# A change to a kernel

A Trainium2 kernel in raw Bass. Each change is traced through the code before it is run; then its result is given, and at the end why.

## The inputs

From the reference program:

~~~python
kernel_name = 'mk_sandwich_d2_jaxref_r4_273b7a'
~~~

The reference program's inputs, by name, type and shape:

~~~text
L0_attn_x: float32 [8, 512, 256]
L0_attn_qkv_w: float32 [256, 768]
L0_attn_qkv_b: float32 [768]
L0_attn_rq_w: float32 [256, 64]
L0_attn_rq_b: float32 [64]
L0_attn_rkv_w: float32 [256, 128]
L0_attn_rkv_b: float32 [128]
L0_attn_rout_w: float32 [64, 256]
L0_attn_rout_b: float32 [256]
L0_attn_out_w: float32 [256, 256]
L0_attn_out_b: float32 [256]
L0_attn_gl_w: float32 [16, 1]
L0_attn_gr_w: float32 [16, 1]
L0_ffn_W1: float32 [1024, 256]
L0_ffn_b1: float32 [1024]
L0_ffn_W2: float32 [256, 1024]
L0_ffn_b2: float32 [256]
L1_attn_W_r: float32 [256, 256]
L1_attn_W_k: float32 [256, 256]
L1_attn_W_v: float32 [256, 256]
L1_attn_W_w: float32 [256, 256]
L1_attn_W_o: float32 [256, 256]
L1_attn_u: float32 [16, 16]
L1_attn_tm_r: float32 [256]
L1_attn_tm_k: float32 [256]
L1_attn_tm_v: float32 [256]
L1_attn_tm_w: float32 [256]
L1_attn_ln_w: float32 [16]
L1_attn_ln_b: float32 [16]
L1_ffn_input_ids: int32 [2, 128]
L1_ffn_gate_w: float32 [16, 256]
L1_ffn_gate_b: float32 [16]
L1_ffn_w13: float32 [16, 256, 256]
L1_ffn_w2: float32 [16, 256, 128]
L1_ffn_w13_s: float32 [256, 256]
L1_ffn_w2_s: float32 [256, 128]
~~~

## The kernel

This version passes the check below. Parts that the changes do not touch are left out, as marked.

~~~python
from contextlib import ExitStack
import concourse.bass as bass
from concourse import mybir
F32 = mybir.dt.float32
F32R = mybir.dt.float32r
BF16 = mybir.dt.bfloat16
ALU = mybir.AluOpType
ACT = mybir.ActivationFunctionType
X = mybir.AxisListType.X
P = 128
B, S, D = 8, 512, 256
NT, NK = S // P, D // P
H, HD = 16, 16
LH, LD, NLAT = 4, 64, 64
CHUNK = S // NLAT
FF = 1024
NF = FF // P
# ... lines 18 to 36 left out
EARLY = 6
# ... lines 38 to 45 left out
PER = dict(
    x_in=16, var=4, rstd=4, normed=2 * NT, turned=2 * NK, evened=2 * NK, x_free=1, a_final=1, own_a=30,
# ... lines 48 to 98 left out
def program(nc, t, out):
# ... lines 100 to 103 left out
    with ExitStack() as ctx:
        before = ctx.enter_context(nc.sbuf_tensor("before", [P, NE], F32))
        rows_out = [ctx.enter_context(nc.semaphore(f"rows_out{i}")) for i in range(2)]
        y_stored = [ctx.enter_context(nc.semaphore(f"y_stored{i}")) for i in range(2)]
        x_stored = ctx.enter_context(nc.semaphore("x_stored"))
        mid_token_layers(nc, t, x3, x_rows, y_shared, before, rows_out, y_stored, x_stored)
        expert_layer(nc, t, x3, x_rows, y_rows, y_shared, before, rows_out, y_stored, x_stored, out)
class Own:
    def __init__(self, eng, sem, per):
        self.eng, self.sem, self.per, self.n, self.base = eng, sem, per, 0, 0
    def start(self, b):
        self.base, self.n = b * self.per, 0
    def link(self, ins, tick=None):
        self.n += 1
        ins.then_inc(self.sem, 1)
        self.eng.wait_ge(self.sem, self.base + self.n)
        if tick is not None:
            self.eng.memset(tick, 0.0)
    def end(self):
        assert self.n == self.per, f"{self.n} links in a batch, not {self.per}"
def mid_token_layers(nc, t, x3, x_rows, y_shared, before, rows_out, y_stored, x_stored):
    with ExitStack() as ctx:
        def sb(name, shape, dt=F32):
            return ctx.enter_context(nc.sbuf_tensor(name, shape, dt))
        score_banks = [ctx.enter_context(nc.psum_tensor(f"bank_s{i}", [P, 2, 512], F32)) for i in range(2)]
# ... lines 129 to 134 stand in the diff
        setup_own = ctx.enter_context(nc.semaphore("setup_own"))
        s_zero = ctx.enter_context(nc.semaphore("s_zero"))
        act_own = ctx.enter_context(nc.semaphore("act_own"))
        e_loaded = ctx.enter_context(nc.semaphore("e_loaded"))
        e_const = ctx.enter_context(nc.semaphore("e_const"))
        e_x_in = [ctx.enter_context(nc.semaphore(f"e_x_in{i}")) for i in range(2)]
        ident = sb("ident", [P, P])
        ident_b = sb("ident_b", [P, P], BF16)
        blockones = sb("blockones", [P, P])
        sel_sum = sb("sel_sum", [P, 4, 32])
        headones = sb("headones", [P, P])
        sel_v = sb("sel_v", [P, HD, P], F32R)
        parmask = sb("parmask", [P, 2])
        lhmask = sb("lhmask", [LD, LH])
# ... lines 149 to 152 left out
        wqkv = sb("wqkv", [P, NK, 3 * D])
        qkb = sb("qkb", [P, 4])
        kb_par = sb("kb_par", [P, 2, 2])
        wrq = sb("wrq", [P, NK, LD])
        rqb = sb("rqb", [LD, 1])
        wrkv = sb("wrkv", [P, NK, 2 * LD])
        rkb = sb("rkb", [LD, 1])
        rvb = sb("rvb", [LD, LD])
        wrout = sb("wrout", [LD, D])
        wout = sb("wout", [P, NK, D])
        vb = sb("vb", [P, D])
        routb = sb("routb", [P, D])
        outb = sb("outb", [P, D])
        glr = sb("glr", [P, 2, HD])
        w1t = sb("w1t", [P, NK, FF], F32R)
        w2t = sb("w2t", [P, NF, D], F32R)
        b1 = sb("b1", [P, NF])
        b2 = sb("b2", [P, NK])
        wrk = sb("wrk", [P, 5, NK, D])
        tm = sb("tm", [P, 4, NK])
        u_c = sb("u_c", [P, NK])
        lnwb = sb("lnwb", [P, 2])
        mhalf = sb("mhalf", [P, 64])
        tick = sb("tick", [P, 1])[:]
        x_new = sb("x_new", [P, NT, D])
        x_tok = sb("x_tok", [P, NT, D])
        xT = sb("xT", [P, NK, S])
# ... lines 180 to 186 left out
        kT = sb("kT", [P, 2, 2, S])
        work = sb("work", [P, 12, S])
# ... lines 189 to 193 left out
        small = sb("small", [P, 6, 64])
        pt = sb("pt", [P, 2, 2, 512])
        probs = sb("probs", [P, 2, 2, 512])
        v_tok = sb("v_tok", [P, NT, H, 32])
# ... lines 198 to 201 left out
        r_xT = sb("r_xT", [P, NK, S + 2])
        r_work = sb("r_work", [P, 12, S])
        r_small = sb("r_small", [P, 5, 64])
        v_hi = sb("v_hi", [P, NK, S], F32R)
        v_lo = sb("v_lo", [P, NK, S], F32R)
        kvb = sb("kvb", [P, 2, S])
        s_buf = sb("s_buf", [P, 2, S + 2])
        p_buf = sb("p_buf", [P, 4, S])
        ones = s_buf[:, 0, 0:P]
# ... lines 211 to 214 left out
        A0, A1, A2, A3, A4, R0, R1, R2 = bank
# ... lines 216 to 246 left out
        RB = (R0, R1, R2)
        def row_of(n):
            return 4 * (n % 4) + n % HD // 4
        def p_slot(n):
            i = n % 8
# ... lines 252 to 312 stand in the diff
                store(b - 1)
            store(B - 2)
            def load_early_x(b):
                sp.wait_ge(x_stored, 16 * (b + 1))
                sp.dma_start(e_x[b % 2], rows(x3[b:b + 1])).then_inc(e_x_in[b % 2], 16)
            def store_shared(b):
                sp.wait_ge(sem["fy_sb"], after("fy_sb", 2 * b + 2))
                sp.dma_start(rows(y_shared[b:b + 1]), e_y[b % 2]).then_inc(y_stored[b % 2], 16)
# ... lines 321 to 323 left out
            sp.dma_start(e_ones, t["c_ones"]).then_inc(e_loaded, 16)
            sp.dma_start(e_tri, t["c_wmask"][:, 0:P]).then_inc(e_loaded, 16)
            sp.dma_start(e_gate_w, t["gate_w"].rearrange("(k p) n -> p k n", p=P)).then_inc(e_loaded, 16)
            sp.dma_start(e_gate_b, t["gate_b"].partition_broadcast(P)).then_inc(e_loaded, 16)
# ... lines 328 to 331 left out
                    sp.wait_ge(sem["normed"], after("normed", b + 1))
                    load_early_x(b + 2)
                store_shared(b)
            store(B - 1)
# ... lines 336 to 376 stand in the diff
                own.link(ins, tick)
                for i in range(NT):
                    ins = V.bn_aggr(mv[:, side, i, :], st[:, side, i, :])
                own.link(ins)
# ... lines 381 to 383 left out
            def normalize(side, dst, src, name):
                for i in range(NT):
                    ins = V.tensor_scalar(as_tiles(dst)[:, i, :], src(i), mv[:, side, i, 0:1], rstd[:, side, i:i + 1],
                                          ALU.subtract, ALU.mult)
# ... lines 388 to 390 left out
            def attention_ffn(b):
                own = Own(ve, sem["own_a"], PER["own_a"])
                own.start(b)
                ve.wait_ge(sem["x_in"], at(b, "x_in", 16))
# ... lines 395 to 402 left out
                def v_out(i, src):
                    ve.wait_ge(sem["v_ps"], at(b, "v_ps", i + 1))
                    V.tensor_tensor(v_tok[:, 2 * i:2 * i + 2, :, 0:HD], src[:].rearrange("p (a h d) -> p a h d", a=2, d=HD),
                                    bc(vb[:].rearrange("p (h d) -> p h d", d=HD).unsqueeze(1), P, 2, H, HD), ALU.add).then_inc(sem["v_sb"], 1)
# ... lines 407 to 412 left out
                V.tensor_tensor(rv_sb[:], A4[0:NLAT, NLAT:NLAT + LD], rvb[:], ALU.add).then_inc(sem["rk_sb"], 1)
# ... lines 414 to 430 left out
                V.tensor_tensor(work[:, 4, 0:256].rearrange("p (a d) -> p a d", d=16), A4[:, 0:256].rearrange("p (a d) -> p a d", d=16),
                                bc(small[:, 3, 0:16].unsqueeze(2), P, 16, 16), ALU.mult).then_inc(sem["lat_normed"], 1)
# ... lines 433 to 440 left out
                def local_out(c):
# ... lines 442 to 444 left out
                    own.link(V.reciprocal(r, o[:, :, :, HD]))
                    own.link(V.tensor_tensor(r, r, row_loc[:, :, 4 * c:4 * c + 4], ALU.mult))
                    V.tensor_tensor(as_tiles(work[:, 0:2, :])[:, :, 64 * c:64 * c + 64].rearrange("p i (h d) -> p i h d", d=HD), o[:, :, :, 0:HD],
                                    bc(r.unsqueeze(3), P, NT, 4, HD), ALU.mult).then_inc(sem["loc"], 1)
                rem = work[:, 6:8, :]
                ve.wait_ge(sem["remote_ps"], at(b, "remote_ps", 1))
                for i, src in enumerate((A2, A3)):
                    ins = V.tensor_tensor(rem[:, i, :].rearrange("p (a d) -> p a d", a=2), src[:].rearrange("p (a d) -> p a d", a=2),
                                          bc(routb[:].unsqueeze(1), P, 2, D), ALU.add)
# ... lines 454 to 456 left out
                yield "scores0"
                for n in range(N_LOC + 2):
                    if n > NT and n % NT == 1:
                        yield f"turn_o{n // NT - 1}"
# ... lines 461 to 466 stand in the diff
                own.link(V.tensor_tensor(heads(c1), heads(loc), bc(glr[:, 0, :].unsqueeze(1), P, 64, HD), ALU.mult))
                ve.wait_ge(sem["remote_gr"], at(b, "remote_gr", 1))
                own.link(V.tensor_tensor(c1, c1, work[:, 10:12, :], ALU.add))
                V.tensor_reduce(small[:, 4, :], heads(c1), X, ALU.add).then_inc(sem["gate_z"], 1)
                yield "gate"
                ve.wait_ge(sem["gate_e"], at(b, "gate_e", 1))
                own.link(V.tensor_scalar(small[:, 5, :], small[:, 5, :], 1.0, None, ALU.add))
                own.link(V.reciprocal(small[:, 5, :], small[:, 5, :]))
                ve.wait_ge(sem["diff"], at(b, "diff", 1))
                own.link(V.tensor_tensor(heads(c1), heads(work[:, 4:6, :]), bc(small[:, 5, :].unsqueeze(2), P, 64, HD), ALU.mult))
# ... lines 477 to 480 left out
                for i, src in enumerate((A2, A3)):
                    ins = V.tensor_tensor(yt[:, 2 * i:2 * i + 2, :], src[:].rearrange("p (a d) -> p a d", a=2),
                                          bc(outb[:].unsqueeze(1), P, 2, D), ALU.add)
# ... lines 484 to 489 left out
                V.tensor_tensor(x_tok[:], x_new[:], as_tiles(xn), ALU.add).then_inc(sem["x_free"], 1)
# ... lines 491 to 512 left out
                V.tensor_tensor(x_tok[:], x_tok[:], as_tiles(xn), ALU.add).then_inc(sem["a_final"], 1)
                own.end()
                yield "resid2"
            def rwkv_head(b):
                own = Own(ve, sem["own_b"], PER["own_b"])
# ... lines 518 to 542 left out
                V.tensor_tensor(r_work[:, 10:12, :], rf, ek, ALU.mult).then_inc(sem["rb"], 1)
# ... lines 544 to 550 left out
                def kv(n):
# ... lines 552 to 554 left out
                    V.tensor_tensor(kvb[:, n % 2, :], kf[:, n // HD, :], RB[n % 2][:], ALU.mult).then_inc(sem["kv"], 1)
# ... lines 556 to 574 left out
            def rwkv_tail(b):
                own = Own(ve, sem["own_c"], PER["own_c"])
# ... lines 577 to 605 left out
                V.tensor_tensor(heads(on), heads(od), bc(r_small[:, 4, :].unsqueeze(2), P, 64, HD), ALU.mult).then_inc(sem["o_norm"], 1)
                yield "o_norm"
                ve.wait_ge(sem["o_aff"], at(b, "o_aff", 2))
                V.tensor_tensor(r_work[:, 6:8, :], r_work[:, 4:6, :], rf, ALU.mult).then_inc(sem["y_in"], 1)
# ... lines 610 to 618 left out
            def expert_rows():
                own = Own(ve, sem["own_a"], PER["own_a"])
# ... lines 621 to 629 left out
                for b in range(EARLY):
# ... lines 631 to 646 left out
                    if b == 0:
                        ve.wait_ge(sem["q_sb"], after("q_sb", 1))
                        V.tensor_tensor(e_w_lo, e_w_raw, e_w_hi.bitcast(F32), ALU.subtract).then_inc(sem["k_sb"], 1)
                    yield "turn"
                    for k in range(NK):
                        ve.wait_ge(sem["evened"], after("evened", NK * b + k + 1))
                        V.tensor_tensor(e_xl[:, k, :], e_xf[:, k, :], e_xh[:, k, :].bitcast(F32), ALU.subtract).then_inc(sem["f_lo"], 1)
# ... lines 654 to 692 left out
                    ve.wait_ge(sem["g_hi"], after("g_hi", b + 1))
                    V.tensor_tensor(e_hl, e_hf, e_hh.bitcast(F32), ALU.subtract).then_inc(sem["f_y"], 1)
                    yield "down"
                yield from STEPS_ROWS[:8]
            batches_woven(ve, ORDER["vector"], ORDER_END["vector"], attention_ffn, rwkv_head, rwkv_tail, expert_rows)
# ... lines 698 to 706 stand in the diff
                G.tensor_tensor(rstd[:, side], vare[:, side], mhalf[:, 0:NT], ALU.pow).then_inc(sem[r], 1)
            def attention_ffn(b):
                for name in STEPS_A:
                    if name == "norm1":
                        root(b, 0, 1)
                    if name == "scores0":
                        gp.wait_ge(sem["remote"], at(b, "remote", 1))
# ... lines 714 to 719 stand in the diff
                        root(b, 0, 2)
                    if name == "norm2":
                        root(b, 0, 3)
                    if name == "ffn_tok":
                        root(b, 0, 4)
                    yield name
            def rwkv_head(b):
                rf = r_work[:, 8:10, :]
                for name in STEPS_HEAD:
                    if name == "rnorm":
                        root(b, 1, 1)
                    if name == "scan0":
                        gp.wait_ge(s_zero, 1)
                        gp.wait_ge(sem["r_f"], at(b, "r_f", 2))
                    n = int(name[4:]) if name.startswith("scan") else -1
                    if 0 <= n < N_SCAN:
                        gp.wait_ge(sem["state"], at(b, "state", n + 1))
                        if n >= 8:
                            gp.wait_ge(sem["summed"], at(b, "summed", n // 4 - 1))
                        G.tensor_tensor(p_slot(n), s_buf[:, n % 2, 0:S], rf[:, n // HD, :], ALU.mult).then_inc(sem["rs"], 1)
# ... lines 740 to 745 left out
            def expert_rows():
                gp.wait_ge(sem["a_final"], B)
                G.iota(e_y_row, [[TOPK * P, NT], [0, NE]], base=-1, channel_multiplier=TOPK, allow_small_or_imprecise_dtypes=True)
                G.iota(e_first, [[0, NT], [REGION, NE]], base=1, channel_multiplier=0, allow_small_or_imprecise_dtypes=True).then_inc(e_const, 1)
                def put(b, n):
                    for i, k in ((n // 2, n % 2 * 2), (n // 2, n % 2 * 2 + 1)):
                        G.indirect_dma_start(x_rows, bass.IndirectOffsetOnAxis(e_slot[:, b % 2, i, k:k + 1], 0), e_xr[b % 2][:, i, :], None
                                             ).then_inc(rows_out[b % 2], 16)
                for b in range(EARLY + 1):
                    for n, name in enumerate(STEPS_ROWS[:8]):
                        if n == 0 and b < EARLY:
                            gp.wait_ge(sem["var"], after("var", b + 1))
                            G.tensor_tensor(rstd[:, 0], vare[:, 0], mhalf[:, 0:NT], ALU.pow).then_inc(sem["rstd"], 1)
                        if b:
                            if n == 0:
                                gp.wait_ge(sem["loc"], after("loc", 2 * b))
                            put(b - 1, n)
                        yield name
            batches_woven(gp, ORDER["gpsimd"], ORDER_END["gpsimd"], attention_ffn, rwkv_head, rwkv_tail, expert_rows)
# ... lines 765 to 770 stand in the diff
                for k, src in enumerate((A0, A1)):
                    sc.wait_ge(sem["turned"], at(b, "turned", k + 1))
                    A(xT[:, k, :], src[:], ACT.Copy).then_inc(sem["evened"], 1)
                yield "turn1"
                for i, src in enumerate((A2, A3)):
                    sc.wait_ge(sem["q_ps"], at(b, "q_ps", i + 1))
                    A(qT[:, i, :], src[:], ACT.Identity, bias=qkb[:, i:i + 1]).then_inc(sem["q_sb"], 1)
                yield "q"
                for i, src in enumerate((A0, A1)):
                    sc.wait_ge(sem["k_ps"], at(b, "k_ps", i + 1))
                    for par in range(2):
                        A(kT[:, i, par, :], src[:], ACT.Identity, bias=kb_par[:, par, i:i + 1], scale=parmask[:, par:par + 1]).then_inc(sem["k_sb"], 1)
                yield "k"
                sc.wait_ge(sem["rq_ps"], at(b, "rq_ps", 1))
                A(work[0:LD, 5, :], A3[0:LD, :], ACT.Identity, bias=rqb[:, 0:1]).then_inc(sem["rq_sb"], 1)
                yield "v"
                for i in range(2):
                    sc.wait_ge(sem["lat_sub"], at(b, "lat_sub", i + 1))
                    A(work[:, 2 + i, :], work[:, i, :], ACT.Exp, scale=0.25).then_inc(sem["lat_exp"], 1)
                yield "lat_scores"
                for half in range(2):
                    for c, src in enumerate((A2, A3)):
                        i = 2 * half + c
                        sc.wait_ge(sem["lat_turned"], at(b, "lat_turned", i + 1))
                        A(work[0:NLAT, 8 + i, :], src[0:NLAT, :], ACT.Copy).then_inc(sem["lat_probs"], 1)
# ... lines 796 to 806 left out
                A(work[0:LD, 5, :], A0[0:LD, :], ACT.Copy).then_inc(sem["lat_nt_sb"], 1)
# ... lines 808 to 824 left out
                A(small[:, 5, :], small[:, 4, :], ACT.Exp, scale=-1.0).then_inc(sem["gate_e"], 1)
                yield "gate"
                for k, src in enumerate((A0, A1)):
                    sc.wait_ge(sem["mixed_t"], at(b, "mixed_t", k + 1))
                    A(work[:, 8 + k, :], src[:], ACT.Copy).then_inc(sem["mixed_sb"], 1)
# ... lines 830 to 837 left out
                for f in range(NF + 2):
                    if f < NF:
# ... lines 840 to 847 left out
                        A(g_hi[:, f % 2, :], work[:, f % 2, :], ACT.Copy).then_inc(sem["g_hi"], 1)
                    yield f"ffn{f}"
                sc.wait_ge(sem["f_y"], at(b, "f_y", NF))
                for k, src in enumerate((A3, A4)):
                    A(work[:, 2 + k, :], src[:], ACT.Identity, bias=b2[:, k:k + 1]).then_inc(sem["fy_sb"], 1)
# ... lines 853 to 855 left out
            def rwkv_head(b):
# ... lines 857 to 860 left out
                A(x_b[:], x_tok[:], ACT.Copy).then_inc(sem["x_kept"], 1)
                yield "rnorm"
                for k in range(NK):
                    sc.wait_ge(sem["r_turned"], at(b, "r_turned", k + 1))
                    A(r_xT[:, k, 1:S + 1], RB[k][:], ACT.Copy).then_inc(sem["r_xt"], 1)
# ... lines 866 to 875 left out
                for g in range(2):
                    A(kf[:, g, :], RB[(4 + g) % 3][:], ACT.Copy)
                    A(ek[:, g, :], RB[(4 + g) % 3][:], ACT.Exp, bias=u_c[:, g:g + 1]).then_inc(sem["k_f"], 1)
# ... lines 879 to 891 left out
            def rwkv_tail(b):
                for name in STEPS_TAIL:
                    if name == "o_tok":
                        sc.wait_ge(sem["o_diff"], at(b, "o_diff", 1))
                        A(r_work[:, 6:8, :], r_work[:, 4:6, :], ACT.Square).then_inc(sem["o_sq"], 1)
                    if name == "o_back":
                        sc.wait_ge(sem["o_back"], at(b, "o_back", 1))
                        for g, src in enumerate((R2, R0)):
                            A(r_work[:, 4 + g, :], src[:], ACT.Identity, bias=lnwb[:, 1:2], scale=lnwb[:, 0:1]).then_inc(sem["o_aff"], 1)
# ... lines 901 to 927 left out
                        A(e_y[b % 2][:, 2 * j:2 * j + 2, :], src[:].rearrange("p (a d) -> p a d", d=D), ACT.Copy).then_inc(sem["fy_sb"], 1)
                    yield "down"
                yield from STEPS_ROWS[:8]
            batches_woven(sc, ORDER["scalar"], ORDER_END["scalar"], attention_ffn, rwkv_head, rwkv_tail, expert_rows)
# ... lines 932 to 942 stand in the diff
                    T.matmul(dst[:], ident_b[:], wmask[:].rearrange("p a m -> p (a m)"), start=True, stop=True)
            def turn(b, name, n, out_name, dst, src):
                for k in range(NK):
                    for i in range(NT):
                        if k == 0:
                            pe.wait_ge(sem[name], at(b, name, NT * n + i + 1))
                        ins = T.transpose(dst[k][:, i * P:(i + 1) * P], as_tiles(src)[:, i, k * P:(k + 1) * P], ident[:])
                    ins.then_inc(sem[out_name], 1)
            def project(dst, w, src, cols=P):
                for k in range(NK):
                    ins = T.matmul(dst, w[:, k, :], src[:, k, :], start=k == 0, stop=k == NK - 1)
                return ins
            def to_tokens(dst, src, w):
                for i in range(NT):
                    for k in range(NK):
                        ins = T.matmul(dst[i // 2][:, (i % 2) * D:(i % 2) * D + D], src[:, k, i * P:(i + 1) * P],
                                       w[:, k, :], start=k == 0, stop=k == NK - 1)
                return ins
            def attention_ffn(b):
# ... lines 962 to 976 left out
                for i, dst in enumerate((A2, A3)):
                    project(dst[:], wqkv[:, :, i * P:(i + 1) * P], xT[:]).then_inc(sem["q_ps"], 1)
                yield "q"
                for i, dst in enumerate((A0, A1)):
                    project(dst[:], wqkv[:, :, D + i * P:D + (i + 1) * P], xT[:]).then_inc(sem["k_ps"], 1)
# ... lines 982 to 991 left out
                project(A3[0:LD, :], wrq[:], xT[:]).then_inc(sem["rq_ps"], 1)
# ... lines 993 to 995 left out
                project(A4[0:NLAT, NLAT:NLAT + LD], poolx[:, 1], wrkv[:, :, LD:2 * LD]).then_inc(sem["rkv_ps"], 1)
# ... lines 997 to 1075 left out
                for n in range(N_LOC + 2):
# ... lines 1077 to 1081 left out
                    if n < N_LOC:
                        for x in range(2):
                            pe.wait_ge(sem["probs"], at(b, "probs", 2 * n + x + 1))
                            for c in range(2 if n % NT == 0 else 4):
                                ins = T.transpose(score_banks[n % 2][:, x, c * P:(c + 1) * P], probs[:, n % 2, x, c * P:(c + 1) * P], ident[:])
# ... lines 1087 to 1092 stand in the diff
                repeat(A2, 6)
                pe.wait_ge(sem["gate_z"], at(b, "gate_z", 1))
                repeat(A2, 4)
                pe.wait_ge(sem["gate_e"], at(b, "gate_e", 1))
                repeat(A2, 8)
                pe.wait_ge(sem["mixed"], at(b, "mixed", 1))
                for k, dst in enumerate((A0, A1)):
                    for i in range(NT):
                        c = (i % 2) * D + k * P
                        ins = T.transpose(dst[:, i * P:(i + 1) * P], work[:, 2 + i // 2, c:c + P], ident[:])
# ... lines 1103 to 1105 left out
                to_tokens((A2, A3), work[:, 8:10, :], wout[:]).then_inc(sem["out_ps"], 1)
# ... lines 1107 to 1121 left out
                def up(f):
                    if f >= 3:
                        pe.wait_ge(sem["g_hi"], at(b, "g_hi", f - 2))
                    for k in range(NK):
                        for c, part in enumerate((hiT, loT)):
                            ins = T.matmul(bank[f % 3][:], w1t[:, k, f * P:(f + 1) * P], part[:, k, :],
                                           start=k == 0 and c == 0, stop=k == NK - 1 and c == 1)
                    ins.then_inc(sem["h_ps"], 1)
                def down(f):
                    pe.wait_ge(sem["g_lo"], at(b, "g_lo", f + 1))
                    for k, dst in enumerate((A3, A4)):
                        for c, part in enumerate((g_hi[:, f % 2, :], g_lo[:, f % 2, :])):
                            ins = T.matmul(dst[:], w2t[:, f, k * P:(k + 1) * P], part, start=f == 0 and c == 0,
                                           stop=f == NF - 1 and c == 1)
# ... lines 1136 to 1141 stand in the diff
                    if f >= 2:
                        down(f - 2)
                    yield f"ffn{f}"
                yield "ffn_y"
                repeat(A2, 4)
                pe.wait_ge(sem["fy_sb"], at(b, "fy_sb", 2))
                for i in range(NT):
                    for k in range(NK):
                        ins = T.transpose((A0, A1)[i // 2][:, (i % 2) * D + k * P:(i % 2) * D + (k + 1) * P],
                                          work[:, 2 + k, i * P:(i + 1) * P], ident[:])
# ... lines 1152 to 1154 left out
            def rwkv_head(b):
                yield "rnorm"
                turn(b, "r_normed", 0, "r_turned", (R0, R1), r_xn)
# ... lines 1158 to 1190 left out
                def spread_v(n):
# ... lines 1192 to 1195 left out
                    T.matmul(RB[n % 2][:], sel_v[:, j, :], v_lo[:, g, :], start=False, stop=True).then_inc(sem["v_bc"], 1)
# ... lines 1197 to 1215 left out
            def rwkv_tail(b):
# ... lines 1217 to 1237 left out
                to_tokens((R1, R2), r_work[:, 6:8, :], wrk[:, 4]).then_inc(sem["w_ps"], 1)
# ... lines 1239 to 1293 left out
def expert_layer(nc, t, x3, x_rows, y_rows, y_shared, before, rows_out, y_stored, x_stored, out):
    with ExitStack() as ctx:
        def sb(name, shape, dt=F32):
            return ctx.enter_context(nc.sbuf_tensor(name, shape, dt))
        def semaphores(name, n):
            return [ctx.enter_context(nc.semaphore(f"m_{name}{i}")) for i in range(n)]
        bank = [ctx.enter_context(nc.psum_tensor(f"mbank{i}", [P, 512], F32)) for i in range(8)]
        sem = {n: ctx.enter_context(nc.semaphore("m_" + n)) for n in (*PER2, *PER4)}
        loaded = ctx.enter_context(nc.semaphore("m_loaded"))
# ... lines 1303 to 1305 left out
        x_in = semaphores("x_in", 2)
        w_split = ctx.enter_context(nc.semaphore("m_w_split"))
        w_hi_made = ctx.enter_context(nc.semaphore("m_w_hi_made"))
        const_ready = ctx.enter_context(nc.semaphore("m_const_ready"))
        rows_empty = ctx.enter_context(nc.semaphore("m_rows_empty"))
        own_done = ctx.enter_context(nc.semaphore("m_own_done"))
        list_ready = ctx.enter_context(nc.semaphore("m_list_ready"))
        NX = NE + 1
        ident = sb("m_ident", [P, P])
        ones = sb("m_ones", [P, P])
# ... lines 1316 to 1318 left out
        mhalf = sb("m_mhalf", [P, NT])
# ... lines 1320 to 1354 left out
        x_tok = [x_all[:, b] for b in range(EARLY, B)]
# ... lines 1356 to 1397 left out
        def bc(ap, *shape):
            return ap.broadcast_to(shape)
        N_LOAD = 6
        EXPERTS = [NE] + list(range(NE))
        rows = lambda ap: ap.rearrange("o (t p) d -> p (o t) d", p=P)
# ... lines 1403 to 1409 left out
        def _(sp):
            def load_late_x(b):
                if EARLY + b == B - 1:
                    sp.wait_ge(x_stored, 16 * B)
                sp.dma_start(x_tok[b], rows(x3[EARLY + b:EARLY + b + 1])).then_inc(x_in[b], 16)
            if LATE > 1:
                load_late_x(0)
            sp.dma_start(ident[:], t["c_ident"]).then_inc(loaded, 16)
            sp.dma_start(ones[:], t["c_ones"]).then_inc(loaded, 16)
            sp.dma_start(tri[:], t["c_wmask"][:, 0:P]).then_inc(loaded, 16)
            sp.dma_start(gate_w[:], t["gate_w"].rearrange("(k p) n -> p k n", p=P)).then_inc(loaded, 16)
            sp.dma_start(gate_b[:], t["gate_b"].partition_broadcast(P)).then_inc(loaded, 16)
            sp.dma_start(mhalf[:], t["c_mhalf"][:, 0:NT]).then_inc(loaded, 16)
# ... lines 1423 to 1450 left out
            for g in range(1, N_GROUPS):
                if g <= EARLY:
                    sp.dma_start(x_all[:, g - 1], rows(x3[g - 1:g])).then_inc(x_in[0], 16)
                if g == 1:
                    sp.wait_ge(w_split, NX)
                if g <= n_ahead:
                    sp.dma_start(y_sh[g - 1], rows(y_shared[g - 1:g])).then_inc(x_in[0], 16)
# ... lines 1458 to 1468 left out
            for b in range(n_ahead, EARLY):
                sp.dma_start(y_sh[b], rows(y_shared[b:b + 1])).then_inc(x_in[1], 16)
# ... lines 1471 to 1475 left out
            for b in range(B):
                sp.wait_ge(sem["x_final"], b + 1)
                sp.dma_start(rows(out[b:b + 1]), x_all[:, b]).then_inc(sem["x_out"], 16)
            sp.wait_ge(sem["x_out"], B * 16)
        @block.vector
        def _(ve):
            V = nc.vector
            own = Own(ve, own_done, 0)
            def start_stats(b):
                ve.wait_ge(x_in[b % 2], 16 * (b // 2 + 1))
# ... lines 1486 to 1493 left out
            ve.wait_ge(loaded, 16 * N_LOAD)
# ... lines 1495 to 1503 left out
            V.tensor_scalar(tri[:], tri[:], 0.0, None, ALU.max).then_inc(const_ready, 1)
            def weights_low(n):
                ve.wait_ge(w_hi_made, n + 1)
                c = EXPERTS[n] * WE
                V.tensor_tensor(w_lo[:, c:c + WE], w_raw[:, n % W_RING, :], w_hi[:, c:c + WE].bitcast(F32), ALU.subtract).then_inc(w_split, 1)
# ... lines 1509 to 1515 left out
            def x_low(b, k):
                ve.wait_ge(sem["x_f"], at(b, "x_f", k + 1))
                V.tensor_tensor(xl[:, k, :], xf[:, k, :], xh[:, k, :].bitcast(F32), ALU.subtract).then_inc(sem["x_lo"], 1)
# ... lines 1519 to 1550 left out
            def hidden(b):
                ve.wait_ge(sem["silu"], at(b, "silu", 1))
                ve.wait_ge(sem["gate_up_ps"], at(b, "gate_up_ps", 2))
                V.tensor_tensor(hf, sg, bank[1][:], ALU.mult).then_inc(sem["h_f"], 1)
            def low(b):
                ve.wait_ge(sem["h_hi"], at(b, "h_hi", 1))
                V.tensor_tensor(hl[:], hf, hh[:].bitcast(F32), ALU.subtract).then_inc(sem["h_lo"], 1)
            ve.wait_ge(const_ready, 2)
# ... lines 1559 to 1576 left out
            V.memset(said[:, 2:3], 0.0).then_inc(const_ready, 1)
# ... lines 1578 to 1592 left out
            V.memset(said[:, 3:4], 0.0).then_inc(const_ready, 1)
# ... lines 1594 to 1603 left out
            def low_h(s):
                ve.wait_ge(sem["h_hi"], at(LATE, "h_hi", 0) + s + 1)
                V.tensor_tensor(s_hl[:, s % SLOTS, :], h_ps[s % SLOTS], s_hh[:, s % SLOTS, :].bitcast(F32), ALU.subtract).then_inc(sem["h_lo"], 1)
            def low_x(s):
                ve.wait_ge(sem["x_f"], at(LATE, "x_f", 0) + s + 1)
                V.tensor_tensor(s_xl[:, s % SLOTS, :], x_ps[s % SLOTS], s_xh[:, s % SLOTS, :].bitcast(F32), ALU.subtract).then_inc(sem["x_lo"], 1)
# ... lines 1610 to 1638 left out
            def end_sum(b):
# ... lines 1640 to 1642 left out
                if b == 0:
                    ve.wait_ge(x_in[0], 16 * (len(range(0, LATE, 2)) + EARLY + n_ahead))
                if b == n_ahead:
                    ve.wait_ge(x_in[1], 16 * (len(range(1, LATE, 2)) + EARLY - n_ahead))
# ... lines 1647 to 1672 left out
        def _(gp):
            G = nc.gpsimd
            gp.wait_ge(loaded, 16 * N_LOAD)
# ... lines 1676 to 1678 left out
            G.iota(steps[:], [[0, NE], [P, 32]], base=0, channel_multiplier=0, allow_small_or_imprecise_dtypes=True).then_inc(const_ready, 1)
# ... lines 1680 to 1953 left out
    own = k < i
# ... lines 1955 to 1968 left out
def kernel(**inputs):
# ... lines 1970 to 1992 left out
    t["lnwb"] = np.stack([np.tile(a["L1_attn_ln_w"], 8), np.tile(a["L1_attn_ln_b"], 8)], 1)
# ... lines 1994 to 2006 left out
~~~

## The check

Each version is built for the chip and then run in the instruction-level simulator with its race detector on. The run must end, and the outputs must be finite and agree with the reference within bounds. A version can fail by a data race, a semaphore race, a deadlock, NaN or inf, wrong values, a read of memory that it has not written, or a refusal by the build. The simulator fills memory that was never written with NaN and refuses most reads of bytes that still belong to an earlier tile.

## Change 1, to the kernel above

~~~diff
--- before.py
+++ after.py
@@ -129,6 +129,7 @@
         bank = [score_banks[i // 2][:, i % 2, :] for i in range(4)] + [ctx.enter_context(nc.psum_tensor(f"bank{i}", [P, 512], F32)) for i in range(4, 8)]
         sem = {n: ctx.enter_context(nc.semaphore(n)) for n in PER if n != "x_out"}
         loaded = ctx.enter_context(nc.semaphore("loaded"))
+        late_loaded = ctx.enter_context(nc.semaphore("late_loaded"))
         const_ready = ctx.enter_context(nc.semaphore("const_ready"))
         tern_sum = ctx.enter_context(nc.semaphore("tern_sum"))
         tern_tot = ctx.enter_context(nc.semaphore("tern_tot"))
@@ -252,61 +253,51 @@
             return p_buf[:, i, :] if i < 4 else r_work[:, (0, 1, 4, 5)[i - 4], :]
         def at(b, name, k):
             return b * PER[name] + k
-        raw = work[:, :, :].rearrange("p a s -> p (a s)")
-        qT_kT_raw = kT[:].rearrange("p a c s -> p (a c s)")
-        n_load = [0]
+        raw = r_work[:].rearrange("p a s -> p (a s)")
+        raw_v, negative = kvb[:, 0, :], p_buf[:].rearrange("p a s -> p (a s)")
+        N_LOAD, N_LATE = 23, 26
         block = ctx.enter_context(nc.Block())
         def bc(ap, *shape):
             return ap.broadcast_to(shape)
         @block.sync
         def _(sp):
             def load(dst, src):
-                n_load[0] += 1
                 sp.dma_start(dst, src).then_inc(loaded, 16)
+            def load_late(dst, src):
+                sp.dma_start(dst, src).then_inc(late_loaded, 16)
+            rows = lambda ap: ap.rearrange("o (t p) d -> p (o t) d", p=P)
+            sp.dma_start(x_new[:], rows(t["x"][0:1])).then_inc(sem["x_in"], 16)
             load(ident[:], t["c_ident"])
-            load(blockones[:], t["c_blockones"])
-            load(ones, t["c_ones"])
+            load(wqkv[:], t["wqkv"].rearrange("(k p) n -> p k n", p=P))
+            load(xT[:, 0, :], t["c_wmask"])
+            load(x_tok[:].rearrange("p a d -> p (a d)"), t["c_lmask"])
+            load(mhalf[:], t["c_mhalf"])
+            load(qkb[:], t["qkb"])
             load(parmask[:], t["c_parmask"])
+            load(vb[:], t["vb"].partition_broadcast(P))
             load(lhmask[:], t["c_lhmask"])
             load(row_loc[:], t["c_rowloc"])
             load(row_lat[:], t["c_rowlat"])
-            load(mhalf[:], t["c_mhalf"])
-            load(wqkv[:], t["wqkv"].rearrange("(k p) n -> p k n", p=P))
-            load(qkb[:], t["qkb"])
-            load(wrq[:], t["wrq"].rearrange("(k p) n -> p k n", p=P))
-            load(rqb[:], t["rqb"])
-            load(wrkv[:], t["wrkv"].rearrange("(k p) n -> p k n", p=P))
-            load(rkb[:], t["rkb"])
-            load(rvb[:], t["rvb"].partition_broadcast(LD))
-            load(wrout[:], t["wrout"])
-            load(wout[:], t["wout"].rearrange("(k p) n -> p k n", p=P))
-            load(vb[:], t["vb"].partition_broadcast(P))
-            load(routb[:], t["routb"].partition_broadcast(P))
-            load(outb[:], t["outb"].partition_broadcast(P))
-            load(glr[:, 0, :], t["gl"].partition_broadcast(P))
-            load(glr[:, 1, :], t["gr"].partition_broadcast(P))
-            load(b1[:], t["b1"])
-            load(b2[:], t["b2"])
-            load(wrk[:, 1:5], t["wrk"][1:5].rearrange("w (k p) n -> p w k n", p=P))
-            load(r_work[:, 0, :], t["wrk"][0].rearrange("(k p) n -> p k n", p=P))
-            load(tm[:], t["tm"])
-            load(u_c[:], t["u"])
-            load(lnwb[:], t["lnwb"])
-            load(raw[:, 0:2048], t["w1"].rearrange("(k p) n -> p k n", p=P))
-            load(raw[:, 2048:4096], t["w2"].rearrange("(k p) n -> p k n", p=P))
+            load(blockones[:], t["c_blockones"])
+            load_late(ones, t["c_ones"])
+            load_late(b1[:], t["b1"])
+            load_late(b2[:], t["b2"])
+            load_late(raw[:, 0:2048], t["w1"].rearrange("(k p) n -> p k n", p=P))
+            load_late(raw[:, 2048:4096], t["w2"].rearrange("(k p) n -> p k n", p=P))
+            load_late(wrk[:, 1:5], t["wrk"][1:5].rearrange("w (k p) n -> p w k n", p=P))
+            load_late(raw_v, t["wrk"][0].rearrange("(k p) n -> p k n", p=P))
             sel_rows = t["c_selv"].rearrange("(h j) n -> j h n", j=HD)
             for j in range(HD):
-                load(raw[8 * j:8 * j + 8, 4096:6144], sel_rows[j])
-            load(xT[:, 0, :], t["c_wmask"])
-            load(x_tok[:].rearrange("p a d -> p (a d)"), t["c_lmask"])
-            rows = lambda ap: ap.rearrange("o (t p) d -> p (o t) d", p=P)
+                load_late(raw[8 * j:8 * j + 8, 4096:6144], sel_rows[j])
+            load_late(tm[:], t["tm"])
+            load_late(u_c[:], t["u"])
+            load_late(lnwb[:], t["lnwb"])
             def next_x(b):
                 sp.wait_ge(sem["x_free"], at(b, "x_free", 1))
                 sp.dma_start(x_new[:], rows(t["x"][bass.ds(b + 1, 1)])).then_inc(sem["x_in"], 16)
             def store(b):
                 sp.wait_ge(sem["x_final"], at(b, "x_final", 1))
                 sp.dma_start(rows(x3[bass.ds(b, 1)]), x_b[:]).then_inc(x_stored, 16)
-            sp.dma_start(x_new[:], rows(t["x"][0:1])).then_inc(sem["x_in"], 16)
             next_x(0)
             with sp.Fori(1, B - 1) as b:
                 next_x(b)
@@ -336,41 +327,57 @@
         @block.vector
         def _(ve):
             V = nc.vector
-            own = Own(ve, setup_own, 0)
-            ve.wait_ge(loaded, 16 * n_load[0])
+            setup = Own(ve, setup_own, 0)
+            setup.link(V.memset(v_tok[:].rearrange("p a h d -> p (a h d)"), 0.0))
+            V.memset(v_tok[:, :, :, HD], 1.0)
+            ve.wait_ge(loaded, 16 * N_LOAD)
             V.tensor_copy(ident_b[:], ident[:])
-            own.link(V.memset(sel_sum[:].rearrange("p a m -> p (a m)"), 0.0))
-            own.link(V.tensor_copy(headones[:].rearrange("p (j h) -> p j h", h=8),
-                                   bc(blockones[:].rearrange("p (h j) -> p j h", j=HD)[:, 0:1, :], P, HD, 8)))
-            for a in range(4):
-                V.tensor_copy(sel_sum[:, a, 8 * a:8 * a + 8], headones[:, 0:8])
-            for k in range(NK):
-                for g in range(2):
-                    V.tensor_copy(wrk[:, 0, k, g * P:(g + 1) * P].rearrange("p (j h) -> p j h", j=HD),
-                                  r_work[:, 0, k * D + g * P:k * D + (g + 1) * P].rearrange("p (h j) -> p j h", j=HD))
-            V.tensor_copy(sel_v[:].rearrange("p a m -> p (a m)"), raw[:, 4096:6144])
             V.tensor_copy(wmask[:].rearrange("p a m -> p (a m)"), xT[:, 0, 0:512])
             V.tensor_copy(lmask[:].rearrange("p a m -> p (a m)"), x_tok[:].rearrange("p a d -> p (a d)"))
-            own.link(V.memset(v_tok[:].rearrange("p a h d -> p (a h d)"), 0.0))
-            V.memset(v_tok[:, :, :, HD], 1.0)
             for par in range(2):
                 V.tensor_scalar(kb_par[:, par, :], qkb[:, 2:4], parmask[:, par:par + 1], None, ALU.mult)
             V.tensor_scalar(qkb[:, 0:2], qkb[:, 0:2], 0.25, None, ALU.mult)
-            V.tensor_scalar(wqkv[:, :, 0:D], wqkv[:, :, 0:D], 0.25, None, ALU.mult)
-            for i in range(2):
-                V.tensor_reduce(small[:, i, 0:1], raw[:, 2048 * i:2048 * i + 2048], X, ALU.add,
+            V.tensor_scalar(wqkv[:, :, 0:D], wqkv[:, :, 0:D], 0.25, None, ALU.mult).then_inc(const_ready, 1)
+            def selectors():
+                ve.wait_ge(late_loaded, 16 * N_LATE)
+                setup.link(V.memset(sel_sum[:].rearrange("p a m -> p (a m)"), 0.0))
+                setup.link(V.tensor_copy(headones[:].rearrange("p (j h) -> p j h", h=8),
+                                         bc(blockones[:].rearrange("p (h j) -> p j h", j=HD)[:, 0:1, :], P, HD, 8)))
+                for a in range(4):
+                    V.tensor_copy(sel_sum[:, a, 8 * a:8 * a + 8], headones[:, 0:8])
+            def by_channel():
+                for k in range(NK):
+                    for g in range(2):
+                        V.tensor_copy(wrk[:, 0, k, g * P:(g + 1) * P].rearrange("p (j h) -> p j h", j=HD),
+                                      raw_v[:, k * D + g * P:k * D + (g + 1) * P].rearrange("p (h j) -> p j h", j=HD))
+            def ternary_sum(i):
+                V.tensor_reduce(r_small[:, i, 0:1], raw[:, 2048 * i:2048 * i + 2048], X, ALU.add,
                                 apply_absolute_value=True).then_inc(tern_sum, 1)
-            ve.wait_ge(tern_tot, 1)
-            for i in range(2):
-                own.link(V.tensor_scalar(small[:, i, 1:2], bank[0][:, i:i + 1], 1.0 / (FF * D), 1e-8, ALU.mult, ALU.max))
-                own.link(V.tensor_scalar(small[:, i, 2:3], small[:, i, 1:2], 0.5, None, ALU.mult))
-                own.link(V.tensor_scalar(small[:, i, 3:4], small[:, i, 1:2], -0.5, None, ALU.mult))
-                w = raw[:, 2048 * i:2048 * i + 2048]
-                neg = qT_kT_raw
+            def ternary_below(i):
+                ve.wait_ge(tern_tot, 1)
+                setup.link(V.tensor_scalar(r_small[:, i, 1:2], R0[:, i:i + 1], 1.0 / (FF * D), 1e-8, ALU.mult, ALU.max))
+                setup.link(V.tensor_scalar(r_small[:, i, 2:3], r_small[:, i, 1:2], 0.5, None, ALU.mult))
+                setup.link(V.tensor_scalar(r_small[:, i, 3:4], r_small[:, i, 1:2], -0.5, None, ALU.mult))
+                setup.link(V.tensor_scalar(negative, raw[:, 2048 * i:2048 * i + 2048], r_small[:, i, 3:4], None, ALU.is_lt))
+            def ternary(i):
                 dst = (w1t, w2t)[i][:].rearrange("p a s -> p (a s)")
-                own.link(V.tensor_scalar(neg, w, small[:, i, 3:4], None, ALU.is_lt))
-                own.link(V.scalar_tensor_tensor(dst, w, small[:, i, 2:3], neg, ALU.is_gt, ALU.subtract))
-            V.memset(r_xT[:, :, 0:1], 0.0).then_inc(const_ready, 1)
+                setup.link(V.scalar_tensor_tensor(dst, raw[:, 2048 * i:2048 * i + 2048], r_small[:, i, 2:3], negative,
+                                                  ALU.is_gt, ALU.subtract))
+            def setup_step(n):
+                if n == 1:
+                    selectors()
+                if n == 2:
+                    by_channel()
+                if n == 3:
+                    V.tensor_copy(sel_v[:].rearrange("p a m -> p (a m)"), raw[:, 4096:6144])
+                if n in (4, 5):
+                    ternary_sum(n - 4)
+                if n in (8, 10):
+                    ternary_below(n // 2 - 4)
+                if n in (9, 11):
+                    ternary(n // 2 - 4)
+                if n == 12:
+                    V.memset(r_xT[:, :, 0:1], 0.0).then_inc(const_ready, 1)
             def stats(b, own, side, n, src):
                 for i in range(NT):
                     ins = V.bn_stats(st[:, side, i, :], src(i))
@@ -461,6 +468,8 @@
                         local_out(n // NT - 1)
                     if n + 1 < N_LOC:
                         negmax(n + 1)
+                    if isinstance(b, int):
+                        setup_step(n)
                     yield f"local{n}"
                 loc, c1 = work[:, 0:2, :], work[:, 2:4, :]
                 ve.wait_ge(sem["loc"], at(b, "loc", QUADS))
@@ -698,9 +707,7 @@
         @block.gpsimd
         def _(gp):
             G = nc.gpsimd
-            gp.wait_ge(tern_tot, 1)
-            G.memset(s_buf[:, :, 0:1], 0.0).then_inc(s_zero, 1)
-            gp.wait_ge(const_ready, 1)
+            gp.wait_ge(loaded, 16 * N_LOAD)
             def root(b, side, n):
                 v, r = (("var", "rstd"), ("r_var", "r_rstd"))[side]
                 gp.wait_ge(sem[v], at(b, v, n))
@@ -714,6 +721,9 @@
                         G.tensor_tensor(heads(work[:, 10:12, :]), heads(work[:, 6:8, :]), bc(glr[:, 1, :].unsqueeze(1), P, 64, HD), ALU.mult
                                         ).then_inc(sem["remote_gr"], 1)
                     if name == "gate":
+                        if isinstance(b, int):
+                            gp.wait_ge(tern_tot, 1)
+                            G.memset(s_buf[:, :, 0:1], 0.0).then_inc(s_zero, 1)
                         gp.wait_ge(sem["loc"], at(b, "loc", QUADS))
                         G.tensor_tensor(work[:, 4:6, :], work[:, 0:2, :], work[:, 6:8, :], ALU.subtract).then_inc(sem["diff"], 1)
                     if name == "out":
@@ -765,6 +775,19 @@
         @block.scalar
         def _(sc):
             A = nc.scalar.activation
+            def load(dst, src):
+                sc.dma_start(dst, src).then_inc(loaded, 16)
+            load(wrq[:], t["wrq"].rearrange("(k p) n -> p k n", p=P))
+            load(rqb[:], t["rqb"])
+            load(wrkv[:], t["wrkv"].rearrange("(k p) n -> p k n", p=P))
+            load(rkb[:], t["rkb"])
+            load(rvb[:], t["rvb"].partition_broadcast(LD))
+            load(wrout[:], t["wrout"])
+            load(routb[:], t["routb"].partition_broadcast(P))
+            load(wout[:], t["wout"].rearrange("(k p) n -> p k n", p=P))
+            load(outb[:], t["outb"].partition_broadcast(P))
+            load(glr[:, 0, :], t["gl"].partition_broadcast(P))
+            load(glr[:, 1, :], t["gr"].partition_broadcast(P))
             sc.wait_ge(const_ready, 1)
             def attention_ffn(b):
                 yield "norm1"
@@ -932,11 +955,6 @@
         @block.tensor
         def _(pe):
             T = nc.tensor
-            pe.wait_ge(loaded, 16 * n_load[0])
-            pe.wait_ge(tern_sum, 2)
-            for i in range(2):
-                ins = T.matmul(bank[0][:, i:i + 1], ones, small[:, i, 0:1], start=True, stop=True)
-            ins.then_inc(tern_tot, 1)
             pe.wait_ge(const_ready, 1)
             def repeat(dst, n):
                 for _ in range(n):
@@ -1087,6 +1105,11 @@
                         ins.then_inc(sem["p_turned"], 1)
                     if 1 <= n <= N_LOC:
                         local_values(n - 1)
+                    if isinstance(b, int) and n == 7:
+                        pe.wait_ge(tern_sum, 2)
+                        for i in range(2):
+                            ins = T.matmul(R0[:, i:i + 1], ones, r_small[:, i, 0:1], start=True, stop=True)
+                        ins.then_inc(tern_tot, 1)
                     yield f"local{n}"
                 yield "gate"
                 pe.wait_ge(sem["loc"], at(b, "loc", QUADS))
@@ -1136,6 +1159,8 @@
                     ins.then_inc(sem["f_y"], 1)
                 repeat(A4, 5)
                 pe.wait_ge(sem["f_lo"], at(b, "f_lo", 1))
+                if isinstance(b, int):
+                    pe.wait_ge(const_ready, 2)
                 for f in range(NF + 2):
                     if f < NF:
                         up(f)
~~~

### Trace

1. The hunks in order.
 - A semaphore `late_loaded` is added.
 - `raw` moves from `work` to `r_work`. `raw_v` is `kvb[:, 0, :]` and `negative` is `p_buf`. The constants are `N_LOAD, N_LATE = 23, 26`. Sync loads are reordered and split.
 - Vector setup splits into a prefix, ending in an increment of `const_ready`, and `setup_step(n)`.
 - `setup_step(n)` is called in the local loop when `b` is an int.
 - GpSimd waits on `loaded` directly, and its `s_buf` memset moves to "gate".
 - Scalar issues 11 loads on `loaded`.
 - TensorE loses its setup block, gains the two sum matmuls into `R0` at n == 7, and waits `const_ready` 2 before `up(0)`.

2. Counts. Sync on `loaded`: ident, wqkv, xT, x_tok, mhalf, qkb, parmask, vb, lhmask, row_loc, row_lat, blockones, which is 12. Scalar: wrq, rqb, wrkv, rkb, rvb, wrout, routb, wout, outb, glr twice, which is 11. The sum is 23. Late: ones, b1, b2, w1, w2, wrk 1:5, raw_v make 7; `sel_rows` gives 16; tm, u_c, lnwb give 3. The sum is 26. No old load is dropped.

3. Can a wait on `loaded` pass early with two issuing queues? The Trainium skill's DMA page says only the full count means that the data landed. Vector and GpSimd both wait 368 = 16·23, the total of all increments, so the order between the queues is irrelevant. Vector waits 416 = 16·26 on `late_loaded`, also the total.

4. Does `const_ready` at 1 cover TensorE and Scalar? Vector waits `loaded` 368, then makes `ident_b`, `wmask`, `lmask`, `kb_par`, scaled `qkb` and scaled `wqkv`, and the last of these increments. VectorE is a strict FIFO queue by the skill, and the passing code hung its signal on the last instruction likewise. Scalar overwrites `xT` only after that, so the mask copy has read it. `x_tok` is next written by Vector itself. `v_tok` is zeroed with a link before its column HD is set to 1.0; `v_out` writes 0:HD, disjoint.

5. Who reads late data before it arrives? `b1` and `b2`: Scalar reads them behind `h_ps` and `f_y`, which follow TensorE's `const_ready` 2, which follows Vector's `late_loaded` wait. `w1t` and `w2t` are read only in `up` and `down`, behind the same wait. `sel_v` and `wrk` are read in the rwkv parts, whose TensorE work for batch 0 takes normed `x_tok` after attention. `u_c` and `lnwb` are read by Scalar from R banks filled by that TensorE work. `tm` is read in the rwkv head. `ones` is read by the sum matmuls after `tern_sum` 2, and Vector had waited 416 by then. `headones` and `sel_sum` readers are in omitted lines; the printed names tie them to the rwkv part.

6. Do the staging buffers collide with attention of batch 0? Attention writes, among others, `work`, `small`, `pt`, `probs`, `kT` and the A banks; the late staging is `r_work`, `kvb`, `p_buf`, `r_small` and `R0`, all rwkv storage. The old staging in `work` and `kT` would have collided, and it is gone. Sizes: `r_work` 12·512 = 6144, exactly the top of `raw[:, 4096:6144]`; `p_buf` 4·512 = 2048, equal to one weight; `kvb` row 512 = NK·D; `r_small` columns 0 to 3 of 64, rows 0 and 1 of 5.

7. The setup steps by hand. n=1: wait 416, zero `sel_sum`, link, build `headones`, link, four copies. n=2: four copies out of `raw_v`. n=3: `sel_v`. n=4, 5: sums into `r_small[:, 0..1, 0:1]`, `tern_sum` 1 then 2. n=8: wait `tern_tot`, read `R0[:, 0:1]`, three linked scalars, then `negative`, linked. n=9: `w1t` from `negative`, linked. n=10: `negative` rewritten only after the n=9 link. n=11: `w2t`, linked. n=12: `r_xT` memset, `const_ready` 2. Every same-engine read after write of a statistic has its wait, as the skill requires for VectorE scalars.

8. Is the loop long enough to reach n=12? `N_LOC` is in omitted lines. With local outputs at n // 4 - 1 and 16 heads in `row_loc` slices of 4 per quad, four quads give N_LOC = 16, n to 17. The count then suffices.

9. Could the new waits form a cycle? TensorE at n=7 waits for Vector's n=5 reductions. It has already consumed `probs` for n=7, which needs the maximum from Vector's step 6, so Vector is past step 5. Vector at n=8 waits `tern_tot`, issued by TensorE in step 7; that matmul needs nothing of Vector's step 8. GpSimd waits `tern_tot` at "gate", later still. TensorE before ffn waits for Vector's step 12, which precedes Vector's own gate work. Sync's late loads have no waits before them. No cycle appears.

10. `R0` accesses: two one-column matmuls with start=True in one bank. The second clears bits, not data, by the skill's PSUM page, so column 0 keeps its value. Vector reads after `tern_tot`. TensorE's next write of `R0` is `turn` in the rwkv head, behind `r_normed` from Vector after those reads. No bank conflict.

11. `ones` aliases `s_buf[:, 0, 0:P]`, and the GpSimd memset touches column 0. It waits `tern_tot`, after both matmuls have read. `scan0` still waits `s_zero`. `p_slot` writes to `p_buf` wait `state`, which Vector gives after the setup, so `negative` is finished with.

12. Does `isinstance(b, int)` hold only for batch 0? `batches_woven` is left out. Sync peels only `next_x(0)` in front of its loop, and the ending weave carries `expert_rows`, which reuses attention's place and its `own_a`. A second int batch would repeat the setup, but no printed line shows one. `own_a` stays at 30, because setup links count on `setup`.

13. GpSimd lost its `const_ready` wait. Its first work reads `vare` behind `var`, and `mhalf` and `glr` behind `loaded`. The `work` regions it touches are gated by `remote` and `loc`. This closes.

14. Forecast: a pass. The riskiest new access is the reuse of `r_work` as weight staging under batch 0's attention. It is closed by Vector's own waits on `late_loaded` and in `setup.link`, with `setup_step(12)` ahead of the rwkv head; TensorE's `pe.wait_ge(const_ready, 2)` closes its reads of `w1t` and `w2t`. The remaining doubt is the omitted weave and aliases.

Verdict before the run: it passes the check (chance of passing: 85 in 100).

### Result

The version passed the check.

## Why change 1 passed

A near version deadlocked:

~~~text
DeadlockException: Deadlock detected!
simulate(): machine quiescent with 17 timeline(s) still parked — deadlock:
  core 0 I-161: parked on SemWait { wait: SyncWait { sync_type: semaphore, id: 195, ant_name: Some("loaded"), wait_mode: sem_ge_imm, wait_value: Some(400), wait_reg: None }, receive_overhead_ns: 7 }
  core 0 I-1962: parked on SemWait { wait: SyncWait { sync_type: semaphore, id: 195, ant_name: Some("loaded"), wait_mode: sem_ge_imm, wait_value: Some(400), wait_reg: None }, receive_overhead_ns: 8 }
[cut]
~~~

From that version to this one:

~~~diff
--- before.py
+++ after.py
@@ -256,5 +256,5 @@
         raw = r_work[:].rearrange("p a s -> p (a s)")
         raw_v, negative = kvb[:, 0, :], p_buf[:].rearrange("p a s -> p (a s)")
-        N_LOAD, N_LATE = 25, 26
+        N_LOAD, N_LATE = 23, 26
         block = ctx.enter_context(nc.Block())
         def bc(ap, *shape):
~~~

The easiest place to break was the hand-written total in `N_LOAD, N_LATE = 23, 26`, which replaces the counter `n_load[0]`. Two queues now feed `loaded`. Sync issues 12 loads: ident, wqkv, `xT`, `x_tok`, mhalf, qkb, parmask, vb, lhmask, `row_loc`, `row_lat`, blockones. Scalar issues 11: wrq, rqb, wrkv, rkb, rvb, wrout, routb, wout, outb and two halves of `glr`. Each adds 16, so `loaded` ends at 16·23 = 368, exactly what `ve.wait_ge(loaded, 16 * N_LOAD)` and the GpSimd wait ask for. `late_loaded` gets 7 + 16 + 3 = 26 loads, or 416.

The near version had 25. Its message shows two instructions parked on `loaded` with `wait_value: Some(400)`, which is 16·25. Only 368 can ever arrive. The parked pair are likely the Vector and GpSimd waits. With Vector stopped, `const_ready` never reaches 1, so Scalar and TensorE stop too.

The deciding rule is arithmetic from the code, confirmed by the message: a wait must not exceed the sum of the increments. The lower bound comes from the Trainium skill's DMA page: only the full count means all the data landed, since engines finish independently. A smaller constant is not run.

On a chip. No chip run of this version is shown, and a pass in the simulator leaves that open.

The trace in hindsight. The forecast was right. Step 2 decided it: 12 + 11 = 23 and 7 + 16 + 3 = 26, and the 49 loads in all equal the old ones (33 single loads plus 16 selector rows). Step 3 adds that 368 and 416 are totals, so queue order cannot matter. Step 8 took N_LOC = 16 from slice widths, a guess. Step 12 rested on the left-out `batches_woven`. Steps 5, 10 and 11 leaned on left-out lines for the readers of `headones` and `sel_sum`, and for `r_normed` and `state` as Vector's signals. The pass settles in the simulator that setup completes, that no new wait forms a cycle and that the staging reuse raises no reported race. It does not confirm N_LOC itself.

To carry over. When loads are split over two issuing queues and a running counter becomes a fixed constant, count every increment of each semaphore on all queues, loops included, and compare the total with each wait.
